# A change to a kernel

A Trainium2 kernel in Tile for eight cores. Each change is traced through the code before it is run; then its result is given, and at the end why.

## The inputs

From the reference program:

~~~python
kernel_name = 'mk_macaron_d1_jaxref_r4_c5503c'
~~~

The reference program's inputs, by name, type and shape, before any split over the cores:

~~~text
L0_attn_inputs: bfloat16 [1, 2048, 1024]
L0_attn_conv_w: bfloat16 [3, 1024, 768]
L0_attn_conv_b: bfloat16 [768]
L0_attn_wq: bfloat16 [256, 16, 64]
L0_attn_bq: bfloat16 [16, 64]
L0_attn_wk: bfloat16 [256, 16, 64]
L0_attn_bk: bfloat16 [16, 64]
L0_attn_wv: bfloat16 [256, 16, 64]
L0_attn_bv: bfloat16 [16, 64]
L0_attn_wo: bfloat16 [16, 64, 256]
L0_attn_bo: bfloat16 [256]
L0_attn_proj_w: bfloat16 [256, 1024]
L0_attn_proj_b: bfloat16 [1024]
L0_ffn_weight: bfloat16 [1024, 1024]
L0_ffn_bias: bfloat16 [1024]
L0_ffn_gate_w: bfloat16 [8, 1024]
L0_ffn_in_channel_scale: bfloat16 [8, 1024]
L0_ffn_out_channel_scale: bfloat16 [8, 1024]
~~~

## The kernel

This version passes the check below. Parts that the changes do not touch are left out, as marked.

~~~python
import numpy as np
import concourse.bass as bass
from concourse import mybir
from concourse.kernels.custom_comms.operand import get_peer_info
from concourse.libnrt import ArmIdentity
BF = mybir.dt.bfloat16
F32 = mybir.dt.float32
ALU = mybir.AluOpType
ACTF = mybir.ActivationFunctionType
AX = mybir.AxisListType
P = 128
NT = 8
GROUPS = [list(range(8))]
PE, ACT, DVE, POOL = "PE", "ACT", "DVE", "POOL"
LAT = {PE: 0.19, DVE: 0.17, ACT: 0.08, POOL: 0.08, "DMA": 0.0, "RX": 1.2, "TX": 0.0}
DVE_BIAS = 0.2
BIAS = {"att0": 29.0, "att1": 26.1, "conv0": 12.6, "fpre1": -7.7, "ln1": -60.5, "pre0": 34.6, "pre1": -48.1, "sign": -13.3, "z1": -0.4}
class Bank:
    def __init__(self, shape, dtype):
        self.shape, self.dtype, self.users, self.tile, self.done, self.freed = shape, dtype, [], None, 0, 0.0
    def __getitem__(self, k):
        return self.tile[k]
class Op:
    __slots__ = ("costs", "deps", "fn", "banks", "prio", "succ", "level", "n", "t", "eng", "left", "grp", "key")
class Plan:
    def __init__(self, banks, bias, window=0.06):
        self.ops, self.banks, self.window, self.bias, self.grp = [], banks, window, bias, ""
    def op(self, costs, deps, fn, banks=(), prio=0.0):
        o = Op()
        o.costs, o.fn, o.banks, o.prio, o.n = costs, fn, list(banks), prio, len(self.ops)
        o.grp = self.grp
        o.deps, o.succ, o.t, o.eng = [d for d in deps if d is not None], [], None, None
        for d in o.deps:
            d.succ.append(o)
        for b in o.banks:
            b.users.append(o)
        self.ops.append(o)
        return o
# ... lines 39 to 90 left out
def mm(cols, n=1):
    return cols / 1950.0 + 0.003 * n
def input_shard_spec():
    return {"L0_attn_inputs": (None, ("core_a", "core_b", "hbm"), None)}
def kernel(tc, ins, outs):
# ... lines 96 to 98 left out
    pid = nc.sync.partition_id()
# ... lines 100 to 105 left out
    sel_tab = nc.inline_tensor(sel_np, name="sel_tab")
    from contextlib import ExitStack
    with ExitStack() as es:
        wp = es.enter_context(tc.tile_pool(name="wp", bufs=1))
        ps = es.enter_context(tc.tile_pool(name="ps", bufs=8, space=bass.MemoryType.PSUM))
        ld_cm = tc.tile_pool(name="ld", bufs=1)
        ld = ld_cm.__enter__()
        plan = Plan(8, BIAS)
        op = plan.op
        def f32bank():
            return Bank([P, 512], F32)
        def bfbank():
            return Bank([P, 8, P], BF)
        def sb(shape, dtype, name):
            return wp.tile(shape, dtype, name=name)
        clock = [1.08]
        def load(eng, tile_ap, src, nbytes):
            eng.dma_start(out=tile_ap, in_=src)
            clock[0] += nbytes / 330e3
            return op({"DMA": clock[0] + 0.95}, [], None)
        zero = sb([P, 512], BF, "zero")
        nc.vector.memset(zero[:], 0.0)
        xs, Lx = [], []
        for b in range(2):
# ... lines 130 to 137 left out
            Lic = load(nc.scalar, ic[32 * i:32 * i + 8, :], ins["L0_ffn_in_channel_scale"][:, :], 16384)
        for i in range(2):
            Loc = load(nc.scalar, oc[32 * i:32 * i + 8, :], ins["L0_ffn_out_channel_scale"][:, :], 16384)
        wraw = ld.tile([P, NT, 1024], BF, name="wraw")
        Lw = []
        for i in range(4):
            Lw.append(load(nc.sync, wraw[:, 2 * i:2 * i + 2, :],
                           ins["L0_ffn_weight"][256 * i:256 * (i + 1), :].rearrange("(i p) h -> p i h", p=P), 524288))
        fb = sb([P, 1024], BF, "fb")
        Lfb = load(nc.sync, fb[:], ins["L0_ffn_bias"][:].partition_broadcast(P), 262144)
        cw, Lcw = {}, {}
        sel_f = sb([16, 2], F32, "sel_f")
        braw = sb([32, P], BF, "braw")
        for k in (1, 2, 0):
            cw[k], Lcw[k] = [], []
            for hh in range(2):
                t = sb([P, 4, 768], BF, f"cw{k}_{hh}")
                Lcw[k].append(load(
                    nc.sync, t[:],
                    ins["L0_attn_conv_w"][k, hh * 512:(hh + 1) * 512, :].rearrange("(c p) o -> p c o", p=P), 786432))
                cw[k].append(t)
            if k == 1:
                Lsel = load(nc.sync, sel_f[:], sel_tab[bass.ds(pid, 1), :, :].rearrange("o r c -> (o r) c"), 4096)
        load(nc.sync, braw[0:6, :], ins["L0_attn_conv_b"][:].rearrange("(r p) -> r p", p=P), 4096)
        load(nc.sync, braw[6:14, :], ins["L0_attn_bq"][:, :].rearrange("(r a) e -> r (a e)", a=2), 4096)
        load(nc.sync, braw[14:22, :], ins["L0_attn_bk"][:, :].rearrange("(r a) e -> r (a e)", a=2), 4096)
        load(nc.sync, braw[22:30, :], ins["L0_attn_bv"][:, :].rearrange("(r a) e -> r (a e)", a=2), 4096)
        Lbr = load(nc.sync, braw[30:32, :], ins["L0_attn_bo"][:].rearrange("(r p) -> r p", p=P), 4096)
        wqkv, Lqkv = {}, {}
        for nm in ("wq", "wk", "wv"):
            t = sb([P, 2, 1024], BF, nm)
            Lqkv[nm] = load(nc.sync, t[:], ins["L0_attn_" + nm][:, :, :].rearrange("(c p) h e -> p c (h e)", p=P),
                            524288)
            wqkv[nm] = t
        wo = sb([P, 8, 256], BF, "wo")
        Lwo = load(nc.sync, wo[:], ins["L0_attn_wo"][:, :, :].rearrange("(c a) e d -> (a e) c d", a=2), 524288)
        pw = sb([P, 2, 1024], BF, "pw")
        Lpw = load(nc.sync, pw[:], ins["L0_attn_proj_w"][:, :].rearrange("(c p) o -> p c o", p=P), 524288)
        pb = sb([P, 1024], BF, "pb")
        Lpb = load(nc.sync, pb[:], ins["L0_attn_proj_b"][:].partition_broadcast(P), 262144)
        def copy(e, out_, in_):
            (nc.vector.tensor_copy if e == DVE else nc.scalar.copy)(out_, in_)
        ident = sb([P, P], BF, "ident")
# ... lines 181 to 184 left out
                                    pattern=[[-1, P]], channel_multiplier=1)
            nc.gpsimd.memset(mhalf[:], -0.5)
        Cid = op({POOL: 1.5}, [], consts, prio=1000)
        mask = sb([P, 4, P], BF, "mask")
        def consts2(e):
            nc.gpsimd.memset(mask[:], 0.0)
            nc.gpsimd.affine_select(out=mask[:], in_=mask[:], compare_op=ALU.is_ge, fill=-1e9, base=0,
                                    pattern=[[0, 4], [-1, P]], channel_multiplier=1)
        warm = f32bank()
        def warmup(e):
            for _ in range(8):
                nc.tensor.matmul(warm[:, :], lhsT=zero[:, 0:P], rhs=zero[:], start=True, stop=True)
        op({PE: 3.6}, [], warmup, [warm], prio=1000)
        def transposes(src, dst, dep):
            tp = bfbank()
            outs_ = []
            for q in range(2):
                sl = slice(4 * q, 4 * q + 4)
                def tr(e, q=q):
                    for j in range(4 * q, 4 * q + 4):
                        nc.tensor.transpose(tp[:, j, :], src[:, j * P:(j + 1) * P], ident[:])
                a = op({PE: mm(512, 4)}, [dep[q], Cid], tr, [tp])
                outs_.append(op({DVE: 0.33, ACT: 0.48}, [a], lambda e, sl=sl: copy(e, dst[:, sl, :], tp[:, sl, :]),
                                [tp]))
            return outs_
        def layernorm(src, dst, deps, tag, stats=None):
            stt = sb([P, 2, 6], F32, f"bnst{tag}")
            mv = sb([P, 2], F32, f"mv{tag}")
            ve = sb([P, 1], F32, f"ve{tag}")
            rs = sb([P, 1], F32, f"rs{tag}")
            st_ = []
            for q in range(2):
                if stats is None:
                    st_.append(op({DVE: 0.602}, [deps[q]], lambda e, q=q: nc.vector.bn_stats(
                        out=stt[:, q, :], in_=src[:, q * 512:(q + 1) * 512])))
                else:
                    bk = stats[q][1]
                    st_.append(op({DVE: 0.602}, [stats[q][0]], lambda e, q=q, bk=bk: nc.vector.bn_stats(
                        out=stt[:, q, :], in_=bk[:, :]), [bk]))
            def ag(e):
                nc.vector.bn_aggr(out=mv[:], in_=stt[:].rearrange("p a b -> p (a b)"))
                nc.vector.tensor_scalar(out=ve[:], in0=mv[:, 1:2], scalar1=1e-5, scalar2=None, op0=ALU.add)
            a = op({DVE: 0.28}, st_, ag)
            p_ = op({POOL: 0.505}, [a], lambda e: nc.gpsimd.tensor_tensor(out=rs[:], in0=ve[:], in1=mhalf[:],
                                                                         op=ALU.pow), prio=3)
            return [op({DVE: 0.28}, [p_, deps[q]], lambda e, q=q: nc.vector.tensor_scalar(
                out=dst[:, 512 * q:512 * q + 512], in0=src[:, 512 * q:512 * q + 512], scalar1=mv[:, 0:1],
                scalar2=rs[:], op0=ALU.subtract, op1=ALU.mult)) for q in range(2)]
        hb = [sb([P, 1024], BF, f"h{b}") for b in range(2)]
# ... lines 234 to 237 left out
        ytb = [sb([P, 8, P], BF, f"yt{b}") for b in range(2)]
        ossb = [sb([P, 1024], BF, f"oss{b}") for b in range(2)]
        xbb = [sb([P, 1024], BF, f"xb{b}") for b in range(2)]
        fbh = sb([P, 1024], BF, "fbh")
        gt = sb([P, 8, 8], BF, "gt")
        st = [sb([P, NT, 512], BF, f"st{q}") for q in range(2)]
        gps = bfbank()
# ... lines 245 to 249 left out
        Cfb = op({ACT: 0.95, DVE: 0.35}, [Lfb], lambda e: (
            nc.scalar.mul(fbh[:], fb[:], 0.5) if e == ACT else nc.vector.tensor_scalar(
                out=fbh[:], in0=fb[:], scalar1=0.5, scalar2=None, op0=ALU.mult)))
        def prelude(b, src, deps, f, stats=None):
            ht, yt, oss = htb[b], ytb[b], ossb[b]
            tag = f"_{f}{b}"
# ... lines 256 to 262 left out
            nm = sb([P, 1], F32, "nm" + tag)
# ... lines 264 to 266 left out
            es_ = sb([P, 1], F32, "es" + tag)
# ... lines 268 to 304 left out
                oss_.append(op({ACT: 0.478, DVE: 0.6}, [o_], lambda e, q=q: copy(
                    e, oss[:, q * 512:(q + 1) * 512], osc[q][:, :]), [osc[q]]))
            return yt_, oss_, er_, er2, h_[0]
        ztb = [sb([P, 1024], BF, f"zt{b}") for b in range(2)]
        def zpart(b, pre, xb_, dst, c0, n, sgn):
            yt_, oss_, er_, er2 = pre[:4]
            z = f32bank()
            cnt = [0]
            zs = []
            q, s0 = c0 // 512, c0 % 512
            step = 1024 // n
            def zmm(e, j0):
                for j in range(j0, j0 + step):
                    nc.tensor.matmul(z[:, 0:n], lhsT=ytb[b][:, j, :], rhs=st[q][:, j, s0:s0 + n],
                                     start=cnt[0] == 0, stop=cnt[0] == NT - 1)
                    cnt[0] += 1
            for j0 in range(0, NT, step):
                zs.append(op({PE: mm(n * step, step)}, [yt_[j // 2] for j in range(j0, j0 + step, 2)] + sgn,
                             lambda e, j0=j0: zmm(e, j0), [z]))
            zt = ztb[b]
            cs = slice(c0, c0 + n)
            m_ = op({DVE: 0.13 + n / 960}, zs + [oss_[q], er_], lambda e: nc.vector.scalar_tensor_tensor(
                out=zt[:, cs], in0=z[:, 0:n], scalar=er2[:], in1=ossb[b][:, cs], op0=ALU.mult, op1=ALU.mult), [z])
            return op({DVE: 0.07 + n / 1920, POOL: 0.06 + n / 500}, [m_, xb_], lambda e: (
                nc.vector if e == DVE else nc.gpsimd).tensor_tensor(
                out=dst[:, cs], in0=zt[:, cs], in1=xbb[b][:, cs], op=ALU.add))
        sgn = [[], []]
        pre = [None, None]
        plan.grp = "fpre0"
        pre[0] = prelude(0, xs[0], [Lx[0], Lx[0]], "f")
        plan.grp = "sign"
        for i in range(NT):
            tp = bfbank()
            def wtr(e, i=i, tp=tp):
                for j in range(NT):
                    nc.tensor.transpose(tp[:, j, :], wraw[:, i, j * P:(j + 1) * P], ident[:])
# ... lines 341 to 343 left out
        plan.grp = "fpre1"
        pre[1] = prelude(1, xs[1], [Lx[1], Lx[1]], "f")
        x1 = [sb([P, 1024], BF, f"x1_{b}") for b in range(2)]
        hts = [sb([P, 8, 130], BF, f"hts{b}") for b in range(2)]
        h1 = hb
        xb_ = [op({POOL: 2.07}, [Lx[b], Cfb], lambda e, b=b: nc.gpsimd.tensor_tensor(
            out=xbb[b][:], in0=xs[b][:], in1=fbh[:], op=ALU.add)) for b in range(2)]
        x1_, h1_, hts_ = [], [], []
        for b in range(2):
            plan.grp = f"ln{b}"
            x1_.append([zpart(b, pre[b], xb_[b], x1[b], 512 * q, 512, sgn[q]) for q in range(2)])
            h1_.append(layernorm(x1[b], h1[b], x1_[b], f"_n{b}"))
            hts_.append(transposes(h1[b], hts[b][:, :, 1:129], h1_[b]))
        edge0 = op({ACT: 0.11, DVE: 0.08}, hts_[0] + hts_[1], lambda e: copy(
            e, hts[0][:, :, 129:130], hts[1][:, :, 1:2]))
        edge1 = op({ACT: 0.11, DVE: 0.08}, hts_[0] + hts_[1], lambda e: copy(
            e, hts[1][:, :, 0:1], hts[0][:, :, 128:129]))
        plan.grp = ""
        edges = sb([16, 1024], BF, "edges")
        col = {}
        def halo(e):
            cc = col["cc"]
            i1 = cc.remote_dma_broadcast_einops(edges[0:8, :], h1[0][0:1, :], remote_sem=cc.sems[0],
                                                repeat="R p c -> S (R p) c")
            i2 = cc.remote_dma_broadcast_einops(edges[8:16, :], h1[1][P - 1:P, :], remote_sem=cc.sems[0],
                                                repeat="R p c -> S (R p) c")
            cc.wait_inc(cc.sems[0], i1 + i2, acquire=[edges[:]])
        H = op({POOL: 0.3}, h1_[0] + h1_[1], halo, prio=100)
        Hland = op({"DMA": 4.5}, [H], None)
        sel = sb([16, 2], BF, "sel")
        Csel = op({DVE: 0.07, ACT: 0.1}, [Lsel, x1_[0][0]], lambda e: copy(e, sel[:], sel_f[:]))
        hp = f32bank()
        def halo_pick(e):
            for j in range(NT):
                nc.tensor.matmul(hp[:, 2 * j:2 * j + 2], lhsT=edges[:, j * P:(j + 1) * P], rhs=sel[:],
                                 start=True, stop=True)
        a = op({PE: 0.25}, [Hland, Csel], halo_pick, [hp])
        def halo_put(e, b):
            hpv = hp[:, 0:16].rearrange("p (j c) -> p j c", c=2)
            copy(e, hts[b][:, :, 129 * b:129 * b + 1], hpv[:, :, b:b + 1])
        hal = [op({DVE: 0.08, ACT: 0.08}, [a], lambda e, b=b: halo_put(e, b), [hp]) for b in range(2)]
        bias = sb([P, 32], F32, "bias")
        bq8 = sb([P, 8], F32, "bq8")
        bvb = sb([P, 8], BF, "bvb")
        bps = bfbank()
        a = op({PE: 0.07}, [Lbr, x1_[0][0]], lambda e: nc.tensor.transpose(bps[:, 0, 0:32], braw[:], ident[0:32, 0:32]),
               [bps])
        def bias_out(e):
            nc.scalar.copy(bias[:], bps[:, 0, 0:32])
            nc.scalar.mul(bq8[:], bps[:, 0, 6:14], 0.125)
            nc.scalar.copy(bvb[:], bps[:, 0, 22:30])
        B = op({ACT: 0.25}, [a], bias_out, [bps])
        M = op({POOL: 1.1}, xb_, consts2)
        xc = [sb([P, 6, P], BF, f"xc{b}") for b in range(2)]
        def conv(b):
            cps = [f32bank() for _ in range(2)]
            cnt = [0]
            def tap(e, k, c):
                for m in range(6):
                    nc.tensor.matmul(
                        cps[m // 3][:, (m % 3) * P:(m % 3 + 1) * P],
                        lhsT=cw[k][c // 4][:, c % 4, m * P:(m + 1) * P], rhs=hts[b][:, c, k:k + P],
                        start=cnt[0] == 0 and m % 3 == 0, stop=cnt[0] == 23, skip_group_check=True)
                cnt[0] += 1
            extra = {1: [], 0: [hal[0] if b == 0 else edge1], 2: [edge0 if b == 0 else hal[1]]}
            ops = []
            for k in ((1, 2, 0) if b == 0 else (1, 0, 2)):
                for c in range(8):
                    ops.append(op({PE: mm(768, 6)}, [hts_[b][c // 4], Lcw[k][c // 4]] + extra[k],
                                  lambda e, k=k, c=c: tap(e, k, c), cps))
            res_ = []
            def evac(e, g):
                if e == ACT:
                    for m3 in range(3):
                        m = 3 * g + m3
                        nc.scalar.activation(out=xc[b][:, m, :], in_=cps[g][:, m3 * P:(m3 + 1) * P],
                                             func=ACTF.Identity, bias=bias[:, m:m + 1])
                else:
                    nc.vector.tensor_tensor(
                        out=xc[b][:, 3 * g:3 * g + 3, :],
                        in0=cps[g][:, 0:384].rearrange("p (m t) -> p m t", m=3),
                        in1=bias[:, 3 * g:3 * g + 3].unsqueeze(2).to_broadcast([P, 3, P]), op=ALU.add)
            for g in range(2):
                res_.append(op({DVE: 0.47, ACT: 0.75}, ops + [B], lambda e, g=g: evac(e, g), [cps[g]]))
            return res_
        x2 = [sb([P, 1024], BF, f"x2_{b}") for b in range(2)]
        vhs = [sb([P, 16, 65], BF, f"vh{b}") for b in range(2)]
# ... lines 431 to 439 left out
        a = op({PE: 0.45}, [Lwo, B], fold_bo, [bops])
        BO = op({DVE: 0.07}, [a], lambda e: nc.vector.tensor_tensor(
            out=bo2[:], in0=bops[:, 0:2], in1=bias[:, 30:32], op=ALU.add), [bops])
        def attention(b, xc_):
            qt, kt = sb([P, 8, P], BF, f"qt{b}"), sb([P, 8, P], BF, f"kt{b}")
            ot = sb([P, 8, P], BF, f"ot{b}")
            at = sb([P, 2, P], BF, f"at{b}")
            x1p = xs[b]
            pes = {(g, p): sb([P, 4, P], BF, f"pe{b}{g}{p}") for g in range(2) for p in range(2)}
            pTs = {(g, p): sb([P, 4, P], BF, f"pT{b}{g}{p}") for g in range(2) for p in range(2)}
            ons = [sb([P, 4, 2, 64], BF, f"on{b}{g}") for g in range(2)]
            qk = {}
            for g in range(2):
                for w, dst, off in (("wq", qt, 0), ("wk", kt, 2)):
                    pp = f32bank()
                    def qkmm(e, w=w, off=off, g=g, pp=pp):
                        for m4 in range(4):
                            m = g * 4 + m4
# ... lines 458 to 462 left out
                    def evac(e, dst=dst, off=off, g=g, pp=pp):
                        ppv = pp[:, :].rearrange("p (m t) -> p m t", m=4)
                        o_ = dst[:, g * 4:(g + 1) * 4, :]
                        if e == ACT:
                            for m4 in range(4):
                                m = g * 4 + m4
                                nc.scalar.activation(
                                    out=dst[:, m, :], in_=ppv[:, m4, :], func=ACTF.Identity,
                                    bias=bq8[:, m:m + 1] if off == 0 else bias[:, 14 + m:15 + m],
                                    scale=0.125 if off == 0 else 1.0)
                            return
                        if off == 0:
                            nc.vector.scalar_tensor_tensor(
                                out=o_, in0=ppv, scalar=0.125,
                                in1=bq8[:, g * 4:(g + 1) * 4].unsqueeze(2).to_broadcast([P, 4, P]),
                                op0=ALU.mult, op1=ALU.add)
                        else:
                            nc.vector.tensor_tensor(
                                out=o_, in0=ppv,
                                in1=bias[:, 14 + g * 4:14 + (g + 1) * 4].unsqueeze(2).to_broadcast([P, 4, P]),
                                op=ALU.add)
                    qk[w, g] = op({DVE: 0.602, ACT: 1.0}, [a, B], evac, [pp])
            v_ = []
            for g in range(2):
                pp = f32bank()
                def vmm(e, g=g, pp=pp):
                    for c in range(2):
                        nc.tensor.matmul(pp[:, :], lhsT=xc[b][:, 4 + c, :],
                                         rhs=wqkv["wv"][:, c, g * 512:(g + 1) * 512], start=c == 0, stop=c == 1)
                a = op({PE: mm(1024, 2)}, [Lqkv["wv"], xc_[1]], vmm, [pp])
                v_.append(op({ACT: 0.48, DVE: 0.6}, [a], lambda e, g=g, pp=pp: copy(
                    e, vhs[b][:, g * 8:(g + 1) * 8, 0:64], pp[:, :].rearrange("p (h e) -> p h e", h=8)), [pp]))
            ao = f32bank()
            wos = []
            wcnt = [0]
            for g in range(2):
                s = [f32bank(), f32bank()]
                def scores(e, g=g, s=s):
                    for par in range(2):
                        nc.tensor.matmul(s[par][:, :], lhsT=ident[:], rhs=mask[:].rearrange("p a t -> p (a t)"),
                                         start=True, stop=False, skip_group_check=True)
                    for m4 in range(4):
                        for par in range(2):
                            m = g * 4 + m4
                            nc.tensor.matmul(s[par][:, m4 * P:(m4 + 1) * P], lhsT=qt[par * 64:(par + 1) * 64, m, :],
                                             rhs=kt[par * 64:(par + 1) * 64, m, :], start=False, stop=m4 == 3,
                                             skip_group_check=True)
# ... lines 510 to 512 left out
                for par in range(2):
# ... lines 514 to 521 left out
                    for hf in range(2):
# ... lines 523 to 538 left out
                        pv_.append(op({PE: 0.07}, [c_, v_[g]], pv, [o]))
                    def norm(e, o=o, on=on, par=par, rin=rin):
                        ov_ = o[:, 0:260].rearrange("p (m e) -> p m e", m=4)
                        nc.vector.reciprocal(rin[:], ov_[:, :, 64])
# ... lines 543 to 545 left out
                tp = bfbank()
                def otr(e, on=on, tp=tp):
                    for m4 in range(4):
                        nc.tensor.transpose(tp[:, m4, :], on[:, m4, :, :].rearrange("p a e -> p (a e)"), ident[:])
                t_ = op({PE: mm(512, 4)}, on_, otr, [tp])
                c_ = op({DVE: 0.33, ACT: 0.48}, [t_], lambda e, g=g, tp=tp: copy(
                    e, ot[:, g * 4:(g + 1) * 4, :], tp[:, 0:4, :]), [tp])
                def womm(e, g=g):
                    for m in range(4 * g, 4 * g + 4):
                        for d in range(2):
                            nc.tensor.matmul(ao[:, d * P:(d + 1) * P], lhsT=wo[:, m, d * P:(d + 1) * P],
                                             rhs=ot[:, m, :], start=wcnt[0] == 0, stop=wcnt[0] >= 14,
                                             skip_group_check=True)
                            wcnt[0] += 1
# ... lines 560 to 573 left out
            for q in range(2):
                pp = f32bank()
                def pmm(e, q=q, pp=pp):
                    nc.tensor.matmul(pp[:, :], lhsT=ident[:], rhs=x1p[:, q * 512:(q + 1) * 512],
                                     start=True, stop=False)
# ... lines 579 to 582 left out
                x2_.append((op({ACT: 0.48, DVE: 0.6}, [a], lambda e, q=q, pp=pp: copy(
                    e, x2[b][:, q * 512:(q + 1) * 512], pp[:, :]), [pp]), a, pp))
            return x2_
        res = [sb([P, 1024], BF, f"res{b}") for b in range(2)]
        x2_ = [None, None]
        for b in range(2):
            plan.grp = f"conv{b}"
# ... lines 590 to 596 left out
        ov = out[0, :, :].rearrange("(r b p) d -> b p r d", r=8, b=2)
        pieces = [(0, 0, 512), (0, 512, 512), (1, 0, 256), (1, 256, 256), (1, 512, 256), (1, 768, 256)]
        def send(e, i):
            cc, gath = col["cc"], col["gath"]
            b, c0, n = pieces[i]
            for arm in tc.SwitchCoreId([mybir.EngineType.Pool, mybir.EngineType.SP], n=128):
                rank = arm.logical % 8
                base = arm.logical - rank
                root = arms[base]
                if rank == 0:
                    if i == 0:
                        cc.wait_entry_barrier(synchronizes=[g[:] for g in gath])
                    tot = 0
                    for r in range(1, 8):
                        tot += bin(get_peer_info(arms[base + r], root).peer_dma_mask).count("1")
                    nc.sync.dma_start(out=ov[b, :, 0, c0:c0 + n], in_=res[b][:, c0:c0 + n])
                    cc.wait_inc(cc.sems[i], tot, acquire=[gath[i][:]])
                    nc.sync.dma_start(out=ov[b, :, 1:8, c0:c0 + n], in_=gath[i][:])
                else:
                    info = get_peer_info(arm.pa, root)
                    cc.remote_dma(gath[i][:, rank - 1, :], res[b][:, c0:c0 + n], remote_sem=cc.sems[i],
# ... lines 618 to 634 left out
        order = plan.order()
        for o in plan.ops:
            for bk in o.banks:
                bk.tile = None
        last_sign = max(order.index(o) for o in sgn[0] + sgn[1])
        E = mybir.EngineType
        with tc.manual_schedule(engines={E.PE, E.Activation, E.DVE, E.Pool}):
            cm = tc.collective(replica_groups=GROUPS, shared_outs=[edges[:]], sems=1)
            col["cc"] = cm.__enter__()
            for n, o in enumerate(order):
                for bk in o.banks:
                    if bk.tile is None:
                        bk.tile = ps.tile(bk.shape, bk.dtype, name="ps")
                if o.fn is not None:
                    o.fn(o.eng)
                if n == last_sign:
                    ld_cm.__exit__(None, None, None)
                    gp = es.enter_context(tc.tile_pool(name="gp", bufs=1))
                    col["gath"] = [gp.tile([P, 7, n_], BF, name=f"gath{i}") for i, (_, _, n_) in enumerate(pieces)]
                if o is H:
                    cm.__exit__(None, None, None)
                    cm = tc.collective(replica_groups=GROUPS, shared_outs=[g[:] for g in col["gath"]],
                                       sems=len(pieces))
                    col["cc"] = cm.__enter__()
            cm.__exit__(None, None, None)
~~~

## The check

Each version is built for the chip and then run in the instruction-level simulator with its race detector on. The run must end, and the outputs must be finite and agree with the reference within bounds. A version can fail by a data race, a semaphore race, a deadlock, NaN or inf, wrong values, a read of memory that it has not written, or a refusal by the build. The simulator fills memory that was never written with NaN and refuses most reads of bytes that still belong to an earlier tile. Tile gives a tile its slot at its first write; tiles of one tag take their slots in the order in which the code first writes them, while other ready work may be reordered; a deadlock over slots is found when the kernel is built. The race detector takes semaphore waits and drains, with what follows from them, as order. Queue order serves between TensorE's matmuls and transposes, except in the row-tile case below; on another engine it does not order a compute instruction's write after an earlier compute instruction's read, whatever the distance. It also counts as data races, when nothing orders them, two engines on one PSUM bank and 32-partition quadrant, reads included; two matmuls from different row tiles of one tiling mode into one bank and quadrant; and two Pool instructions in which different Q7 cores both read or both write the same 16 partitions, the cores being counted from each operand's start partition. A wait on an engine's compute instruction covers its earlier compute instructions. Most reads of SBUF or PSUM bytes last written under another tensor's name are refused, padding included.

## Change 1, to the kernel above

~~~diff
--- before.py
+++ after.py
@@ -12,7 +12,7 @@
 NT = 8
 GROUPS = [list(range(8))]
 PE, ACT, DVE, POOL = "PE", "ACT", "DVE", "POOL"
-LAT = {PE: 0.19, DVE: 0.17, ACT: 0.08, POOL: 0.08, "DMA": 0.0, "RX": 1.2, "TX": 0.0}
+LAT = {PE: 0.19, DVE: 0.17, ACT: 0.08, POOL: 0.08, "DMA": 0.0, "RX": 1.2, "TX": 0.0, "LD": 0.95}
 DVE_BIAS = 0.2
 BIAS = {"att0": 29.0, "att1": 26.1, "conv0": 12.6, "fpre1": -7.7, "ln1": -60.5, "pre0": 34.6, "pre1": -48.1, "sign": -13.3, "z1": -0.4}
 class Bank:
@@ -108,8 +108,6 @@
     with ExitStack() as es:
         wp = es.enter_context(tc.tile_pool(name="wp", bufs=1))
         ps = es.enter_context(tc.tile_pool(name="ps", bufs=8, space=bass.MemoryType.PSUM))
-        ld_cm = tc.tile_pool(name="ld", bufs=1)
-        ld = ld_cm.__enter__()
         plan = Plan(8, BIAS)
         op = plan.op
         def f32bank():
@@ -123,6 +121,8 @@
             eng.dma_start(out=tile_ap, in_=src)
             clock[0] += nbytes / 330e3
             return op({"DMA": clock[0] + 0.95}, [], None)
+        def late_load(tile_ap, src, nbytes, after):
+            return op({"LD": nbytes / 330e3}, after, lambda e: nc.sync.dma_start(out=tile_ap, in_=src), prio=500)
         zero = sb([P, 512], BF, "zero")
         nc.vector.memset(zero[:], 0.0)
         xs, Lx = [], []
@@ -138,43 +138,31 @@
             Lic = load(nc.scalar, ic[32 * i:32 * i + 8, :], ins["L0_ffn_in_channel_scale"][:, :], 16384)
         for i in range(2):
             Loc = load(nc.scalar, oc[32 * i:32 * i + 8, :], ins["L0_ffn_out_channel_scale"][:, :], 16384)
-        wraw = ld.tile([P, NT, 1024], BF, name="wraw")
+        wraw = sb([P, NT, 1024], BF, "wraw")
+        big = sb([P, 14336], BF, "big")
         Lw = []
         for i in range(4):
             Lw.append(load(nc.sync, wraw[:, 2 * i:2 * i + 2, :],
                            ins["L0_ffn_weight"][256 * i:256 * (i + 1), :].rearrange("(i p) h -> p i h", p=P), 524288))
+        gs = sb([P, 3, 768], BF, "gs")
+        Lgs = load(nc.sync, gs[:], ins["L0_attn_conv_w"][:, bass.ds(pid * P, P), :].rearrange("k p o -> p k o"),
+                   589824)
         fb = sb([P, 1024], BF, "fb")
         Lfb = load(nc.sync, fb[:], ins["L0_ffn_bias"][:].partition_broadcast(P), 262144)
-        cw, Lcw = {}, {}
         sel_f = sb([16, 2], F32, "sel_f")
+        Lsel = load(nc.sync, sel_f[:], sel_tab[bass.ds(pid, 1), :, :].rearrange("o r c -> (o r) c"), 4096)
         braw = sb([32, P], BF, "braw")
-        for k in (1, 2, 0):
-            cw[k], Lcw[k] = [], []
-            for hh in range(2):
-                t = sb([P, 4, 768], BF, f"cw{k}_{hh}")
-                Lcw[k].append(load(
-                    nc.sync, t[:],
-                    ins["L0_attn_conv_w"][k, hh * 512:(hh + 1) * 512, :].rearrange("(c p) o -> p c o", p=P), 786432))
-                cw[k].append(t)
-            if k == 1:
-                Lsel = load(nc.sync, sel_f[:], sel_tab[bass.ds(pid, 1), :, :].rearrange("o r c -> (o r) c"), 4096)
         load(nc.sync, braw[0:6, :], ins["L0_attn_conv_b"][:].rearrange("(r p) -> r p", p=P), 4096)
         load(nc.sync, braw[6:14, :], ins["L0_attn_bq"][:, :].rearrange("(r a) e -> r (a e)", a=2), 4096)
         load(nc.sync, braw[14:22, :], ins["L0_attn_bk"][:, :].rearrange("(r a) e -> r (a e)", a=2), 4096)
         load(nc.sync, braw[22:30, :], ins["L0_attn_bv"][:, :].rearrange("(r a) e -> r (a e)", a=2), 4096)
         Lbr = load(nc.sync, braw[30:32, :], ins["L0_attn_bo"][:].rearrange("(r p) -> r p", p=P), 4096)
-        wqkv, Lqkv = {}, {}
-        for nm in ("wq", "wk", "wv"):
-            t = sb([P, 2, 1024], BF, nm)
-            Lqkv[nm] = load(nc.sync, t[:], ins["L0_attn_" + nm][:, :, :].rearrange("(c p) h e -> p c (h e)", p=P),
-                            524288)
-            wqkv[nm] = t
-        wo = sb([P, 8, 256], BF, "wo")
-        Lwo = load(nc.sync, wo[:], ins["L0_attn_wo"][:, :, :].rearrange("(c a) e d -> (a e) c d", a=2), 524288)
-        pw = sb([P, 2, 1024], BF, "pw")
-        Lpw = load(nc.sync, pw[:], ins["L0_attn_proj_w"][:, :].rearrange("(c p) o -> p c o", p=P), 524288)
-        pb = sb([P, 1024], BF, "pb")
-        Lpb = load(nc.sync, pb[:], ins["L0_attn_proj_b"][:].partition_broadcast(P), 262144)
+        cw, Lcw = {}, {0: [], 2: []}
+        def cw_src(k, hh):
+            return ins["L0_attn_conv_w"][k, hh * 512:(hh + 1) * 512, :].rearrange("(c p) o -> p c o", p=P)
+        for k in (0, 2):
+            cw[k] = [sb([P, 4, 768], BF, f"cw{k}_{hh}") for hh in range(2)]
+        Lcw[0].append(load(nc.sync, cw[0][0][:], cw_src(0, 0), 786432))
         def copy(e, out_, in_):
             (nc.vector.tensor_copy if e == DVE else nc.scalar.copy)(out_, in_)
         ident = sb([P, P], BF, "ident")
@@ -185,25 +173,75 @@
                                     pattern=[[-1, P]], channel_multiplier=1)
             nc.gpsimd.memset(mhalf[:], -0.5)
         Cid = op({POOL: 1.5}, [], consts, prio=1000)
+        perm = sb([P, P], BF, "perm")
+        permt = sb([P, P], BF, "permt")
+        def consts1(e):
+            nc.gpsimd.memset(perm[:], 1.0)
+            for par in range(2):
+                half = perm[:, 64 * par:64 * par + 64]
+                nc.gpsimd.affine_select(out=half, in_=half, compare_op=ALU.is_equal, fill=0.0, base=-par,
+                                        pattern=[[-2, 64]], channel_multiplier=1)
+        Cpm = op({POOL: 0.6}, [Cid], consts1)
+        pmt = bfbank()
+        a = op({PE: 0.07}, [Cpm], lambda e: nc.tensor.transpose(pmt[:, 0, :], perm[:], ident[:]), [pmt])
+        Cpt = op({DVE: 0.13, ACT: 0.16}, [a], lambda e: (nc.vector.tensor_copy if e == DVE else nc.scalar.copy)(
+            permt[:], pmt[:, 0, :]), [pmt])
+        us = sb([P, 768], BF, "us")
+        u12 = [sb([P, 768], BF, f"u{i}") for i in range(2)]
+        a = op({DVE: 0.47}, [Lgs], lambda e: nc.vector.tensor_tensor(
+            out=us[:], in0=gs[:, 0, :], in1=gs[:, 2, :], op=ALU.add), prio=500)
+        u_ = [op({DVE: 0.47}, [a], lambda e, i=i: nc.vector.tensor_tensor(
+            out=u12[i][:], in0=us[:], in1=gs[:, 1, :], op=(ALU.add, ALU.subtract)[i]), prio=500) for i in range(2)]
+        Ub = [big[:, 6144 * i:6144 * (i + 1)] for i in range(2)]
+        col = {}
+        def gather(e, i):
+            cc = col["cc"]
+            inc = cc.remote_dma_broadcast_einops(Ub[i].rearrange("p (R f) -> p R f", R=8), u12[i][:],
+                                                 remote_sem=cc.sems[1 + i], repeat="R p f -> S p R f")
+            cc.wait_inc(cc.sems[1 + i], inc, acquire=[Ub[i]])
+            if i == 1:
+                nc.gpsimd.memset(cw[0][1][:, 0, 0:1], 0.0)
+        G = [op({POOL: 1.2}, [u_[i]], lambda e, i=i: gather(e, i), prio=600) for i in range(2)]
+        LU = [op({"LD": 4.8}, [G[i]], None, prio=600) for i in range(2)]
+        Lcw[0].append(late_load(cw[0][1][:], cw_src(0, 1), 786432, [G[1]]))
+        prev = Lcw[0][1]
+        def chain(tile_ap, src, nbytes):
+            global_prev.append(late_load(tile_ap, src, nbytes, [G[1], global_prev[-1]]))
+            return global_prev[-1]
+        global_prev = [prev]
+        for hh in range(2):
+            Lcw[2].append(chain(cw[2][hh][:], cw_src(2, hh), 786432))
+        wqkv, Lqkv = {}, {}
+        for nm in ("wq", "wk", "wv"):
+            wqkv[nm] = sb([P, 2, 1024], BF, nm)
+            Lqkv[nm] = chain(wqkv[nm][:], ins["L0_attn_" + nm][:, :, :].rearrange("(c p) h e -> p c (h e)", p=P),
+                             524288)
+        wo = sb([P, 8, 256], BF, "wo")
+        Lwo = chain(wo[:], ins["L0_attn_wo"][:, :, :].rearrange("(c a) e d -> (a e) c d", a=2), 524288)
+        pw = sb([P, 2, 1024], BF, "pw")
+        Lpw = chain(pw[:], ins["L0_attn_proj_w"][:, :].rearrange("(c p) o -> p c o", p=P), 524288)
+        pb = sb([P, 1024], BF, "pb")
+        Lpb = chain(pb[:], ins["L0_attn_proj_b"][:].partition_broadcast(P), 262144)
         mask = sb([P, 4, P], BF, "mask")
         def consts2(e):
             nc.gpsimd.memset(mask[:], 0.0)
-            nc.gpsimd.affine_select(out=mask[:], in_=mask[:], compare_op=ALU.is_ge, fill=-1e9, base=0,
-                                    pattern=[[0, 4], [-1, P]], channel_multiplier=1)
+            mk = mask[:].rearrange("p a (b i) -> p a b i", b=2)
+            nc.gpsimd.affine_select(out=mk, in_=mk, compare_op=ALU.is_ge, fill=-1e9, base=0,
+                                    pattern=[[0, 4], [-1, 2], [-2, 64]], channel_multiplier=1)
         warm = f32bank()
         def warmup(e):
             for _ in range(8):
                 nc.tensor.matmul(warm[:, :], lhsT=zero[:, 0:P], rhs=zero[:], start=True, stop=True)
         op({PE: 3.6}, [], warmup, [warm], prio=1000)
-        def transposes(src, dst, dep):
+        def transposes(src, dst, dep, mat=None):
             tp = bfbank()
             outs_ = []
             for q in range(2):
                 sl = slice(4 * q, 4 * q + 4)
                 def tr(e, q=q):
                     for j in range(4 * q, 4 * q + 4):
-                        nc.tensor.transpose(tp[:, j, :], src[:, j * P:(j + 1) * P], ident[:])
-                a = op({PE: mm(512, 4)}, [dep[q], Cid], tr, [tp])
+                        nc.tensor.transpose(tp[:, j, :], src[:, j * P:(j + 1) * P], (mat or ident)[:])
+                a = op({PE: mm(512, 4)}, [dep[q], Cid if mat is None else Cpm], tr, [tp])
                 outs_.append(op({DVE: 0.33, ACT: 0.48}, [a], lambda e, sl=sl: copy(e, dst[:, sl, :], tp[:, sl, :]),
                                 [tp]))
             return outs_
@@ -238,7 +276,7 @@
         ytb = [sb([P, 8, P], BF, f"yt{b}") for b in range(2)]
         ossb = [sb([P, 1024], BF, f"oss{b}") for b in range(2)]
         xbb = [sb([P, 1024], BF, f"xb{b}") for b in range(2)]
-        fbh = sb([P, 1024], BF, "fbh")
+        fbh = fb
         gt = sb([P, 8, 8], BF, "gt")
         st = [sb([P, NT, 512], BF, f"st{q}") for q in range(2)]
         gps = bfbank()
@@ -305,7 +343,6 @@
                 oss_.append(op({ACT: 0.478, DVE: 0.6}, [o_], lambda e, q=q: copy(
                     e, oss[:, q * 512:(q + 1) * 512], osc[q][:, :]), [osc[q]]))
             return yt_, oss_, er_, er2, h_[0]
-        ztb = [sb([P, 1024], BF, f"zt{b}") for b in range(2)]
         def zpart(b, pre, xb_, dst, c0, n, sgn):
             yt_, oss_, er_, er2 = pre[:4]
             z = f32bank()
@@ -321,7 +358,7 @@
             for j0 in range(0, NT, step):
                 zs.append(op({PE: mm(n * step, step)}, [yt_[j // 2] for j in range(j0, j0 + step, 2)] + sgn,
                              lambda e, j0=j0: zmm(e, j0), [z]))
-            zt = ztb[b]
+            zt = ossb[b]
             cs = slice(c0, c0 + n)
             m_ = op({DVE: 0.13 + n / 960}, zs + [oss_[q], er_], lambda e: nc.vector.scalar_tensor_tensor(
                 out=zt[:, cs], in0=z[:, 0:n], scalar=er2[:], in1=ossb[b][:, cs], op0=ALU.mult, op1=ALU.mult), [z])
@@ -344,7 +381,7 @@
         plan.grp = "fpre1"
         pre[1] = prelude(1, xs[1], [Lx[1], Lx[1]], "f")
         x1 = [sb([P, 1024], BF, f"x1_{b}") for b in range(2)]
-        hts = [sb([P, 8, 130], BF, f"hts{b}") for b in range(2)]
+        hts = [sb([P, 8, P], BF, f"hts{b}") for b in range(2)]
         h1 = hb
         xb_ = [op({POOL: 2.07}, [Lx[b], Cfb], lambda e, b=b: nc.gpsimd.tensor_tensor(
             out=xbb[b][:], in0=xs[b][:], in1=fbh[:], op=ALU.add)) for b in range(2)]
@@ -353,14 +390,9 @@
             plan.grp = f"ln{b}"
             x1_.append([zpart(b, pre[b], xb_[b], x1[b], 512 * q, 512, sgn[q]) for q in range(2)])
             h1_.append(layernorm(x1[b], h1[b], x1_[b], f"_n{b}"))
-            hts_.append(transposes(h1[b], hts[b][:, :, 1:129], h1_[b]))
-        edge0 = op({ACT: 0.11, DVE: 0.08}, hts_[0] + hts_[1], lambda e: copy(
-            e, hts[0][:, :, 129:130], hts[1][:, :, 1:2]))
-        edge1 = op({ACT: 0.11, DVE: 0.08}, hts_[0] + hts_[1], lambda e: copy(
-            e, hts[1][:, :, 0:1], hts[0][:, :, 128:129]))
+            hts_.append(transposes(h1[b], hts[b], h1_[b], perm))
         plan.grp = ""
         edges = sb([16, 1024], BF, "edges")
-        col = {}
         def halo(e):
             cc = col["cc"]
             i1 = cc.remote_dma_broadcast_einops(edges[0:8, :], h1[0][0:1, :], remote_sem=cc.sems[0],
@@ -378,13 +410,46 @@
                 nc.tensor.matmul(hp[:, 2 * j:2 * j + 2], lhsT=edges[:, j * P:(j + 1) * P], rhs=sel[:],
                                  start=True, stop=True)
         a = op({PE: 0.25}, [Hland, Csel], halo_pick, [hp])
-        def halo_put(e, b):
-            hpv = hp[:, 0:16].rearrange("p (j c) -> p j c", c=2)
-            copy(e, hts[b][:, :, 129 * b:129 * b + 1], hpv[:, :, b:b + 1])
-        hal = [op({DVE: 0.08, ACT: 0.08}, [a], lambda e, b=b: halo_put(e, b), [hp]) for b in range(2)]
+        wd = [[sb([P, 8, 64], BF, f"wd{b}{k}") for k in range(4)] for b in range(2)]
+        ev = [hts[b][:, :, 0:64] for b in range(2)]
+        od = [hts[b][:, :, 64:128] for b in range(2)]
+        hpv = lambda: hp[:, 0:16].rearrange("p (j c) -> p j c", c=2)
+        wd_ = [[[], [], [], []] for _ in range(2)]
+        def comb(o_, x_, y_, alu):
+            return lambda e: (nc.vector if e == DVE else nc.gpsimd).tensor_tensor(
+                out=o_(), in0=x_(), in1=y_(), op=alu)
+        for b in range(2):
+            plan.grp = f"ln{b}"
+            for q in range(2):
+                sl = slice(4 * q, 4 * q + 4)
+                def v(t, lo=0, hi=64, sl=sl):
+                    return lambda: t[:, sl, lo:hi]
+                dep = [hts_[b][q]]
+                cost = {DVE: 0.2, POOL: 0.6}
+                wd_[b][1].append([op(cost, dep, comb(v(wd[b][1]), v(ev[b]), v(od[b]), ALU.add))])
+                wd_[b][2].append([op(cost, dep, comb(v(wd[b][2]), v(od[b]), v(ev[b]), ALU.subtract))])
+                wd_[b][0].append([op(cost, dep, comb(v(wd[b][0], 1, 64), v(od[b], 0, 63), v(od[b], 1, 64),
+                                                     ALU.subtract))])
+                wd_[b][3].append([op(cost, dep, comb(v(wd[b][3], 0, 63), v(ev[b], 0, 63), v(ev[b], 1, 64),
+                                                     ALU.subtract))])
+        plan.grp = ""
+        bank = {0: [hp], 1: []}
+        sides = [
+            (0, 0, lambda: hpv()[:, :, 0:1], lambda: od[0][:, :, 0:1], [a] + hts_[0], [hp]),
+            (0, 3, lambda: ev[0][:, :, 63:64], lambda: ev[1][:, :, 0:1], hts_[0] + hts_[1], []),
+            (1, 0, lambda: od[0][:, :, 63:64], lambda: od[1][:, :, 0:1], hts_[0] + hts_[1], []),
+            (1, 3, lambda: ev[1][:, :, 63:64], lambda: hpv()[:, :, 1:2], [a] + hts_[1], [hp]),
+        ]
+        for b, k, x_, y_, dep, bks in sides:
+            at0 = 0 if k == 0 else 63
+            o_ = op({DVE: 0.08}, dep, comb(lambda b=b, k=k, at0=at0: wd[b][k][:, :, at0:at0 + 1], x_, y_,
+                                           ALU.subtract), bks)
+            for q in range(2):
+                wd_[b][k][q].append(o_)
         bias = sb([P, 32], F32, "bias")
         bq8 = sb([P, 8], F32, "bq8")
         bvb = sb([P, 8], BF, "bvb")
+        cb2 = sb([P, 6], F32, "cb2")
         bps = bfbank()
         a = op({PE: 0.07}, [Lbr, x1_[0][0]], lambda e: nc.tensor.transpose(bps[:, 0, 0:32], braw[:], ident[0:32, 0:32]),
                [bps])
@@ -392,39 +457,58 @@
             nc.scalar.copy(bias[:], bps[:, 0, 0:32])
             nc.scalar.mul(bq8[:], bps[:, 0, 6:14], 0.125)
             nc.scalar.copy(bvb[:], bps[:, 0, 22:30])
+            nc.scalar.mul(cb2[:], bps[:, 0, 0:6], 2.0)
         B = op({ACT: 0.25}, [a], bias_out, [bps])
         M = op({POOL: 1.1}, xb_, consts2)
         xc = [sb([P, 6, P], BF, f"xc{b}") for b in range(2)]
+        def weight(k, c):
+            if k in (1, 2):
+                return Ub[k - 1][:, c * 768:(c + 1) * 768]
+            return cw[0 if k == 0 else 2][c // 4][:, c % 4, :]
         def conv(b):
-            cps = [f32bank() for _ in range(2)]
-            cnt = [0]
-            def tap(e, k, c):
-                for m in range(6):
-                    nc.tensor.matmul(
-                        cps[m // 3][:, (m % 3) * P:(m % 3 + 1) * P],
-                        lhsT=cw[k][c // 4][:, c % 4, m * P:(m + 1) * P], rhs=hts[b][:, c, k:k + P],
-                        start=cnt[0] == 0 and m % 3 == 0, stop=cnt[0] == 23, skip_group_check=True)
-                cnt[0] += 1
-            extra = {1: [], 0: [hal[0] if b == 0 else edge1], 2: [edge0 if b == 0 else hal[1]]}
-            ops = []
-            for k in ((1, 2, 0) if b == 0 else (1, 0, 2)):
-                for c in range(8):
-                    ops.append(op({PE: mm(768, 6)}, [hts_[b][c // 4], Lcw[k][c // 4]] + extra[k],
-                                  lambda e, k=k, c=c: tap(e, k, c), cps))
             res_ = []
-            def evac(e, g):
-                if e == ACT:
-                    for m3 in range(3):
-                        m = 3 * g + m3
-                        nc.scalar.activation(out=xc[b][:, m, :], in_=cps[g][:, m3 * P:(m3 + 1) * P],
-                                             func=ACTF.Identity, bias=bias[:, m:m + 1])
-                else:
-                    nc.vector.tensor_tensor(
-                        out=xc[b][:, 3 * g:3 * g + 3, :],
-                        in0=cps[g][:, 0:384].rearrange("p (m t) -> p m t", m=3),
-                        in1=bias[:, 3 * g:3 * g + 3].unsqueeze(2).to_broadcast([P, 3, P]), op=ALU.add)
             for g in range(2):
-                res_.append(op({DVE: 0.47, ACT: 0.75}, ops + [B], lambda e, g=g: evac(e, g), [cps[g]]))
+                cps = [f32bank() for _ in range(2)]
+                cnt = [0, 0]
+                def prod(e, k, c0, g=g, cps=cps, cnt=cnt):
+                    i, slot = (0, k - 1) if k in (1, 2) else (1, k // 3)
+                    for c in (c0, c0 + 1):
+                        for m3 in range(3):
+                            m = 3 * g + m3
+                            at0 = (slot * 3 + m3) * 64
+                            nc.tensor.matmul(cps[i][:, at0:at0 + 64], lhsT=weight(k, c)[:, m * P:(m + 1) * P],
+                                             rhs=wd[b][k][:, c, :], start=cnt[i] == 0, stop=cnt[i] >= 42,
+                                             skip_group_check=True)
+                            cnt[i] += 1
+                ops = {}
+                for k in ((1, 2, 3, 0) if b == 0 else (1, 2, 0, 3)):
+                    ops[k] = []
+                    for c in range(0, 8, 2):
+                        lw = LU[k - 1] if k in (1, 2) else Lcw[0 if k == 0 else 2][c // 4]
+                        ops[k].append(op({PE: mm(384, 6)}, wd_[b][k][c // 4] + [lw],
+                                         lambda e, k=k, c=c, prod=prod: prod(e, k, c), [cps[0 if k in (1, 2) else 1]]))
+                s1, t1 = sb([P, 3, 64], F32, f"s1{b}{g}"), sb([P, 3, 64], F32, f"t1{b}{g}")
+                def pv3(i, slot, cps=cps):
+                    return cps[i][:, slot * 192:(slot + 1) * 192].rearrange("p (m t) -> p m t", m=3)
+                def first(e, g=g, s1=s1, pv3=pv3):
+                    if e == ACT:
+                        for m3 in range(3):
+                            nc.scalar.activation(out=s1[:, m3, :], in_=pv3(0, 0)[:, m3, :], func=ACTF.Identity,
+                                                 bias=cb2[:, 3 * g + m3:3 * g + m3 + 1])
+                    else:
+                        nc.vector.tensor_tensor(
+                            out=s1[:], in0=pv3(0, 0),
+                            in1=cb2[:, 3 * g:3 * g + 3].unsqueeze(2).to_broadcast([P, 3, 64]), op=ALU.add)
+                f_ = op({DVE: 0.27, ACT: 0.6}, ops[1] + [B], first, [cps[0]])
+                t_ = op({DVE: 0.27}, [f_] + ops[2], lambda e, s1=s1, t1=t1, pv3=pv3: nc.vector.tensor_tensor(
+                    out=t1[:], in0=s1[:], in1=pv3(0, 1), op=ALU.add), [cps[0]])
+                v_ = op({DVE: 0.27}, [t_], lambda e, s1=s1, pv3=pv3: nc.vector.tensor_tensor(
+                    out=s1[:], in0=s1[:], in1=pv3(0, 1), op=ALU.subtract), [cps[0]])
+                for k, src, dep, par in ((0, t1, t_, 0), (3, s1, v_, 1)):
+                    res_.append(op({DVE: 0.27}, [dep] + ops[k], lambda e, src=src, par=par, g=g, pv3=pv3:
+                                   nc.vector.scalar_tensor_tensor(
+                                       out=xc[b][:, 3 * g:3 * g + 3, 64 * par:64 * par + 64], in0=src[:], scalar=0.5,
+                                       in1=pv3(1, par), op0=ALU.mult, op1=(ALU.add, ALU.subtract)[par]), [cps[1]]))
             return res_
         x2 = [sb([P, 1024], BF, f"x2_{b}") for b in range(2)]
         vhs = [sb([P, 16, 65], BF, f"vh{b}") for b in range(2)]
@@ -440,13 +524,15 @@
         a = op({PE: 0.45}, [Lwo, B], fold_bo, [bops])
         BO = op({DVE: 0.07}, [a], lambda e: nc.vector.tensor_tensor(
             out=bo2[:], in0=bops[:, 0:2], in1=bias[:, 30:32], op=ALU.add), [bops])
+        def wr4(i, j):
+            return wraw[:, i, 512 * j:512 * j + 512].rearrange("p (m t) -> p m t", m=4)
         def attention(b, xc_):
             qt, kt = sb([P, 8, P], BF, f"qt{b}"), sb([P, 8, P], BF, f"kt{b}")
             ot = sb([P, 8, P], BF, f"ot{b}")
             at = sb([P, 2, P], BF, f"at{b}")
             x1p = xs[b]
-            pes = {(g, p): sb([P, 4, P], BF, f"pe{b}{g}{p}") for g in range(2) for p in range(2)}
-            pTs = {(g, p): sb([P, 4, P], BF, f"pT{b}{g}{p}") for g in range(2) for p in range(2)}
+            pes = {(g, p): wr4(4 * b + 2 * g + p, 0) for g in range(2) for p in range(2)}
+            pTs = {(g, p): wr4(4 * b + 2 * g + p, 1) for g in range(2) for p in range(2)}
             ons = [sb([P, 4, 2, 64], BF, f"on{b}{g}") for g in range(2)]
             qk = {}
             for g in range(2):
@@ -489,7 +575,7 @@
                     for c in range(2):
                         nc.tensor.matmul(pp[:, :], lhsT=xc[b][:, 4 + c, :],
                                          rhs=wqkv["wv"][:, c, g * 512:(g + 1) * 512], start=c == 0, stop=c == 1)
-                a = op({PE: mm(1024, 2)}, [Lqkv["wv"], xc_[1]], vmm, [pp])
+                a = op({PE: mm(1024, 2)}, [Lqkv["wv"]] + xc_[2:], vmm, [pp])
                 v_.append(op({ACT: 0.48, DVE: 0.6}, [a], lambda e, g=g, pp=pp: copy(
                     e, vhs[b][:, g * 8:(g + 1) * 8, 0:64], pp[:, :].rearrange("p (h e) -> p h e", h=8)), [pp]))
             ao = f32bank()
@@ -499,7 +585,7 @@
                 s = [f32bank(), f32bank()]
                 def scores(e, g=g, s=s):
                     for par in range(2):
-                        nc.tensor.matmul(s[par][:, :], lhsT=ident[:], rhs=mask[:].rearrange("p a t -> p (a t)"),
+                        nc.tensor.matmul(s[par][:, :], lhsT=perm[:], rhs=mask[:].rearrange("p a t -> p (a t)"),
                                          start=True, stop=False, skip_group_check=True)
                     for m4 in range(4):
                         for par in range(2):
@@ -546,8 +632,8 @@
                 tp = bfbank()
                 def otr(e, on=on, tp=tp):
                     for m4 in range(4):
-                        nc.tensor.transpose(tp[:, m4, :], on[:, m4, :, :].rearrange("p a e -> p (a e)"), ident[:])
-                t_ = op({PE: mm(512, 4)}, on_, otr, [tp])
+                        nc.tensor.transpose(tp[:, m4, :], on[:, m4, :, :].rearrange("p a e -> p (a e)"), permt[:])
+                t_ = op({PE: mm(512, 4)}, on_ + [Cpt], otr, [tp])
                 c_ = op({DVE: 0.33, ACT: 0.48}, [t_], lambda e, g=g, tp=tp: copy(
                     e, ot[:, g * 4:(g + 1) * 4, :], tp[:, 0:4, :]), [tp])
                 def womm(e, g=g):
@@ -583,7 +669,7 @@
                 x2_.append((op({ACT: 0.48, DVE: 0.6}, [a], lambda e, q=q, pp=pp: copy(
                     e, x2[b][:, q * 512:(q + 1) * 512], pp[:, :]), [pp]), a, pp))
             return x2_
-        res = [sb([P, 1024], BF, f"res{b}") for b in range(2)]
+        res = hb
         x2_ = [None, None]
         for b in range(2):
             plan.grp = f"conv{b}"
@@ -605,13 +691,13 @@
                 root = arms[base]
                 if rank == 0:
                     if i == 0:
-                        cc.wait_entry_barrier(synchronizes=[g[:] for g in gath])
+                        cc.wait_entry_barrier(synchronizes=[big[:]])
                     tot = 0
                     for r in range(1, 8):
                         tot += bin(get_peer_info(arms[base + r], root).peer_dma_mask).count("1")
                     nc.sync.dma_start(out=ov[b, :, 0, c0:c0 + n], in_=res[b][:, c0:c0 + n])
-                    cc.wait_inc(cc.sems[i], tot, acquire=[gath[i][:]])
-                    nc.sync.dma_start(out=ov[b, :, 1:8, c0:c0 + n], in_=gath[i][:])
+                    cc.wait_inc(cc.sems[i], tot, acquire=[gath[i]])
+                    nc.sync.dma_start(out=ov[b, :, 1:8, c0:c0 + n], in_=gath[i])
                 else:
                     info = get_peer_info(arm.pa, root)
                     cc.remote_dma(gath[i][:, rank - 1, :], res[b][:, c0:c0 + n], remote_sem=cc.sems[i],
@@ -636,10 +722,12 @@
         for o in plan.ops:
             for bk in o.banks:
                 bk.tile = None
-        last_sign = max(order.index(o) for o in sgn[0] + sgn[1])
+        last_conv = max(n for n, o in enumerate(order) if PE == o.eng and o.grp in ("conv0", "conv1"))
+        col["gath"] = [big[:, 7 * (1024 * b_ + c_):7 * (1024 * b_ + c_ + n_)].rearrange(
+            "p (r n) -> p r n", r=7) for b_, c_, n_ in pieces]
         E = mybir.EngineType
         with tc.manual_schedule(engines={E.PE, E.Activation, E.DVE, E.Pool}):
-            cm = tc.collective(replica_groups=GROUPS, shared_outs=[edges[:]], sems=1)
+            cm = tc.collective(replica_groups=GROUPS, shared_outs=[edges[:], Ub[0], Ub[1]], sems=3)
             col["cc"] = cm.__enter__()
             for n, o in enumerate(order):
                 for bk in o.banks:
@@ -647,13 +735,9 @@
                         bk.tile = ps.tile(bk.shape, bk.dtype, name="ps")
                 if o.fn is not None:
                     o.fn(o.eng)
-                if n == last_sign:
-                    ld_cm.__exit__(None, None, None)
-                    gp = es.enter_context(tc.tile_pool(name="gp", bufs=1))
-                    col["gath"] = [gp.tile([P, 7, n_], BF, name=f"gath{i}") for i, (_, _, n_) in enumerate(pieces)]
                 if o is H:
                     cm.__exit__(None, None, None)
-                    cm = tc.collective(replica_groups=GROUPS, shared_outs=[g[:] for g in col["gath"]],
-                                       sems=len(pieces))
+                if n == last_conv:
+                    cm = tc.collective(replica_groups=GROUPS, shared_outs=[big[:]], sems=len(pieces))
                     col["cc"] = cm.__enter__()
             cm.__exit__(None, None, None)
~~~

### Trace

1. The diff in order.
 - `LAT` gains "LD". The `ld` pool goes. `late_load` puts SP DMAs into the plan.
 - `wraw` moves to `wp`. `big` [P,14336] BF and `gs` [P,3,768] are new. `cw[1]` goes and `cw[0]`, `cw[2]` stay.
 - `perm`, `permt`, `us`, `u12` are new. `gather` broadcasts `u12` into `Ub` (halves of `big`) on sems 1 and 2. The later weights become a chain of loads.
 - The mask gets permuted columns. `transposes` takes `mat`.
 - `fbh = fb`, `zt = ossb[b]`, `hts` [P,8,128], `res = hb`.
 - The edge copies become `wd` combinations. The conv uses four products per pair of tokens.
 - `pes` and `pTs` become views of `wraw`. `permt` enters `otr`.
 - `gath` becomes views of `big`. The second collective opens at `last_conv`.

2. Space. Added bytes per partition in `wp`: `wraw` 16384, `big` 28672, `gs` 4608, `us` and `u12` 4608, `perm` and `permt` 512, `wd` 8 x 1024 = 8192, `s1`/`t1` 8 x 768 = 6144, `cb2` about 32. That is 69152. Removed: `cw[1]` 12288, `fbh` 2048, `ztb` 4096, `hts` 64, `pes`/`pTs` 16384, `res` 4096, together 38976. The old peak also held 28672 of `gath` in `gp`. Net growth is about 1.5 KiB. The printed tiles come to roughly 190 KiB of 208, and the left-out tiles prevent an exact total. No overflow is shown.

3. Permutation. `base=-par`, pattern `[[-2, 64]]`, multiplier 1 keeps p = 2j + par, so `perm[2j+par, 64par+j]` = 1. The Trainium skill (TensorE: Matmul & The Clock Gate) gives a transpose as `in.T @ identity`. So `hts` column 64·par+j holds token 2j+par: evens in 0:64, odds in 64:128. `Cpm` precedes the transposes.

4. Are the conv sums right? For output pair i: d0 = od[i-1], d1 = ev[i], d2 = od[i], d3 = ev[i+1].
 - `wd1` = ev+od, `wd2` = od-ev, `wd0[1:64]` = od[0:63]-od[1:64], `wd3[0:63]` = ev[0:63]-ev[1:64].
 - The sides fill `wd0[0]` and `wd3[63]`: halo row and od0[0]; ev0[63] and ev1[0]; od0[63] and od1[0]; ev1[63] and halo row. Every column has a writer, and `wd_[b][k][q].append(o_)` makes both halves wait.
 - `u12` is g0+g2±g1. Even = 0.5(m1+m2+2·bias)+m0; odd = 0.5(m1-m2+2·bias)-m3. These equal the three-tap sums, and `cb2` is twice the bias.
 - `s1` is overwritten by `v_`, which depends on `t_`, its earlier reader.

5. Matmul flags. Per bank: k=1 makes 24 matmuls (cnt 0..23), k=2 cnt 24..47. `start` is true at cnt 0 only, so one bit clear; columns (slot·3+m3)·64 run 0..383 and each first write overwrites. Bank 1 does the same in either k order. Is slot 0 read although its matmuls had no `stop`? The PSUM page says `last_mm` has no observable effect on hardware and that a synchronised read inside a group is allowed; `skip_group_check=True` is set. This closes.

6. Bank conflict. `f_` waits for `ops[1]` and `B`, not for `ops[2]`, so DVE or ACT may read `cps[0]` while PE writes k=2 columns in it. The two use one PSUM tile, and Tile serializes any same-bank pair of two engines within a tensor. The same covers `t_` and `v_`, and bank 1 with its two final reads. Closed. In each DVE instruction only one operand is PSUM (`hpv` or `pv3`), and the side ops list DVE only, so Pool never meets PSUM.

7. Gather. Core R holds rows 128R..128R+127 of `conv_w` from `bass.ds(pid * P, P)`. Destination `p R f` puts them at free block R, and `weight` reads `Ub[k - 1][:, c * 768:(c + 1) * 768]`, matching channel block c of `hts`. `cc.wait_inc(..., acquire=[Ub[i]])` precedes the reads; `LU` places the conv after it in the plan. Each half has its own semaphore, and the halo keeps sem 0. No printed line bounds `pid` for 1024 rows; `sel_tab` is already indexed by it.

8. Does the late load stall for ever? The memset of `cw[0][1][:, 0, 0:1]` follows the waits on Pool; the DMA to that tile waits for the memset as a write after write. No gather needs the late loads: `gs` is loaded earlier. No cycle. How `order` treats "LD" is left out.

9. Collectives. `H` closes the first. `G` has no printed edge to `H`; `G` has prio 600 and needs one load and two DVE ops, while `H` needs both normalized blocks. The conv needs `Hland` through the sides, so `last_conv` falls after `H`. A send of block 0 has no edge to conv1; `order` is left out, but the first send lies behind attention and a whole second feed-forward, while conv1 is about 6 µs of PE work.

10. `big` reuse. Peers' pieces land over `Ub`: piece (1,768) ends at 7·2048 = 14336, the tile's end. The second collective opens after the last conv matmul is emitted, with `shared_outs=[big[:]]`, so the conv reads precede peers' writes. Names agree: all are views of `big`.

11. Other aliases. `wraw` is read by the sign transposes; attention needs both x1 halves, each behind `sgn[q]`, so `pes` comes later. `zt` in place over `ossb` has the same index for read and write. `fb` is halved in place once. `res` over `hb`: z needs all eight `yt` blocks, hence all transposes of h; left-out readers of h in `prelude` are not guessed.

12. Attention order. Scores are `perm.T @ mask`: row q' takes natural token 2j+par, and the columns keep p - b - 2i ≥ 0, which is the causal test on natural tokens. v rows are in the same permuted order. `otr` multiplies by `permt`, with `permt[64par+j, 2j+par]` = 1, returning natural order for the residual.

13. `xc_` now has four entries: g0 even, g0 odd, g1 even, g1 odd. `vmm` takes `xc_[2:]`, right for m = 4, 5. The query and key matmuls' dependency line is left out and unchanged. If it named `xc_[0]` alone, odd columns might be read before their write; if it takes the list, it is right. This cannot be decided from what is printed.

14. Weighing: the printed arithmetic, reuse and waits close. What remains lies in left-out lines: the query/key dependency, the "LD" handling; and no printed line bounds `pid`. The riskiest new access is the peers' write into `big` over weights; the late opening closes it. The forecast is a pass.

Verdict before the run: it passes the check (chance of passing: 66 in 100).

### Result

The version passed the check.

## Why change 1 passed

A near version failed with a data race:

~~~text
concourse.bass_interp.WorkerRaceCondition: Worker process crashed during simulation: 1 (exit code 1)
Worker 1 raised bass_rust.RaceCondition: Multi-core race on big_119: prior op issued by core 0, current op issued by core 7 (detected on core 0)
WRITE(big_119) without proper synchronization with prior op READ(big_119) which is core 0 PE instruction #585, but this WRITE is only synchronized with core 0 PE instructions through #472.
Prior Instruction I-3188 :  PE Ldweights in=[dt.bfloat16@big_119_set+3072:[[14336, 128], [1, 128]]] tile_size=(128, 128) tile_position=(0, 0)  layer=timed_kernel
[cut]
~~~

From that version to this one:

~~~diff
--- before.py
+++ after.py
@@ -723,4 +723,5 @@
             for bk in o.banks:
                 bk.tile = None
+        last_conv = max(n for n, o in enumerate(order) if PE == o.eng and o.grp in ("conv0", "conv1"))
         col["gath"] = [big[:, 7 * (1024 * b_ + c_):7 * (1024 * b_ + c_ + n_)].rearrange(
             "p (r n) -> p r n", r=7) for b_, c_, n_ in pieces]
@@ -737,6 +738,6 @@
                 if o is H:
                     cm.__exit__(None, None, None)
-                    cm = tc.collective(replica_groups=GROUPS, shared_outs=[big[:]],
-                                       sems=len(pieces))
+                if n == last_conv:
+                    cm = tc.collective(replica_groups=GROUPS, shared_outs=[big[:]], sems=len(pieces))
                     col["cc"] = cm.__enter__()
             cm.__exit__(None, None, None)
~~~

The riskiest change reuses `big`. It holds the gathered conv weights, read through `Ub[k - 1][:, c * 768:(c + 1) * 768]`, and later the result pieces that the peers write into core 0's `gath` views.

The near version opened the second collective at `if o is H:`, with the same `shared_outs=[big[:]]`. Its message says core 7's write was ordered only after core 0 PE instructions through #472, while the Ldweights #585 still read `big`.

That read starts at element 3072 and spans 128: k=1, c=4, m=0. Rank 7's block of the first piece is `gath[0][:, 6, :]`, elements 3072 to 3583, so the pair is likely that send against that load.

The printed version opens the collective at `if n == last_conv:`, after the last PE operation of `conv0` and `conv1`. Those are the only PE readers of `big` printed. The opening with `shared_outs=[big[:]]` then covers them.

The deciding rule comes from the message and the two differing places: in this kernel the peers' writes are ordered after only those reads that the collective's opening covers. `synchronizes=[big[:]]` alone does not reach later ones.

The Winograd-style sums are exact algebra, and the matmul flags in each bank agree with the PSUM page.

On a chip. No chip run of this version is shown, and a pass in the simulator leaves that open.

The trace in hindsight. Step 10, with the late opening, decided it. Three steps are corrected below.

Step 1: "halves of `big`". Each `Ub` view is 6144 of the tile's 14336 elements per partition, so the two cover 12288 and leave 2048 without weights. Nothing else in the trace turns on it.

Step 8: "The memset of `cw[0][1][:, 0, 0:1]` follows the waits on Pool". `cc.wait_inc` executes nothing by default and holds no engine, so the memset need not wait for the gathers. The late load still follows the memset, as both write that tile, so no cycle appears.

Step 9: "conv1 is about 6 µs of PE work". By the plan's costs it is 2 x 4 x 4 = 32 operations of about 0.215, so about 6.9 µs.

The pass settles, for the simulator's run, the doubts over the query and key dependency, "LD", the bound of `pid` and space. Step 9's place for the first send and step 11's readers of h rested on left-out lines.

To carry over. When a buffer that peers will write through a later collective still holds operands of local work, check that the collective is opened after the last local read; naming the buffer in `synchronizes=` did not cover reads issued after the opening in the near version.
